# A change to a kernel

A Trainium2 kernel in Tile for eight cores. Each change is traced through the code before it is run; then its result is given, and at the end why.

## The inputs

From the reference program:

~~~python
kernel_name = 'mk_xattn_ffn_d1_seqx_r2_b9cb98'
~~~

The reference program's inputs, by name, type and shape, before any split over the cores:

~~~text
x: bfloat16 [16, 512, 512]
ctx_1024: bfloat16 [16, 120, 512]
L0_xattn_Wq: bfloat16 [512, 512]
L0_xattn_Wk: bfloat16 [512, 512]
L0_xattn_Wv: bfloat16 [512, 512]
L0_xattn_Wo: bfloat16 [512, 512]
L0_ffn_w_gate: bfloat16 [1536, 512]
L0_ffn_w_up: bfloat16 [1536, 512]
L0_ffn_w_down: bfloat16 [512, 1536]
~~~

## The kernel

This version passes the check below.

~~~python
import numpy as np
from concourse import mybir, bass
from concourse.libnrt import PhysicalAddress, logical_to_physical_core_id, get_dma_mask_from_physical
A = mybir.AluOpType
AF = mybir.ActivationFunctionType
AX = mybir.AxisListType
ET = mybir.EngineType
BF = mybir.dt.bfloat16
F32 = mybir.dt.float32
I16 = mybir.dt.int16
U16 = mybir.dt.uint16
G8 = [list(range(8))]
MESH = ("core_a", "core_b", "hbm")
QMAX = 32767.0
MAGIC = 12582912.0
SHIFT = 2.0 ** -6
SCALE = 32.0 ** -0.5
SAFE = 82.0
def input_shard_spec():
    return {
        "x": (MESH, None, None),
        "ctx_1024": (MESH, None, None),
        "L0_ffn_w_gate": (MESH, None),
        "L0_ffn_w_up": (MESH, None),
        "L0_ffn_w_down": (MESH, None),
    }
def _consts():
    ident = np.eye(128, dtype=np.float32)
    J = np.zeros((128, 128), np.float32)
    for i in range(64):
        J[2 * i, 2 * i + 1] = -1.0
        J[2 * i + 1, 2 * i] = 1.0
    ones = np.full((128, 32), SHIFT, np.float32)
    inv = 10000.0 ** (-np.arange(0, 32, 2, dtype=np.float64) / 32)
    ang = np.arange(512)[None, :] * inv[(np.arange(128) % 32) // 2][:, None]
    heads = (np.arange(128)[:, None] // 32 == np.arange(4)[None, :]).astype(np.float32)
    parts = [ident, J.T, J, ones, np.cos(ang), np.sin(ang), heads]
    return np.concatenate(parts, 1).astype(mybir.dt.np(BF))
def kernel(tc, ins, outs):
    nc = tc.nc
    V, S, P, T = nc.vector, nc.scalar, nc.gpsimd, nc.tensor
    out = outs[0][:, :, :].flatten_outer_dims()
    with tc.sbuf_pool(name="mem", bufs=1) as mem, tc.sbuf_pool(name="small", bufs=1) as sm:
        _body(tc, nc, V, S, P, T, ins, out, mem, sm)
def _body(tc, nc, V, S, P, T, ins, out, mem, sm):
    uid = [0]
    def st(cols, dt=F32):
        uid[0] += 1
        return sm.tile([128, cols], dt, name="sc%d" % uid[0])
    def at(kb, shape, dt, name, bufs=1):
        return mem.tile(shape, dt, name=name, offset=int(kb * 1024), bufs=bufs)
    CW = 128 * 3 + 32 + 1024 + 4
    cst = at(0, [128, CW], BF, "cst")
    ident, JT, J, ones = cst[:, 0:128], cst[:, 128:256], cst[:, 256:384], cst[:, 384:416]
    cosT, sinT, heads = cst[:, 416:928], cst[:, 928:1440], cst[:, 1440:1444]
    eps = sm.tile([128, 1], F32, name="eps")
    V.memset(eps[:], 1e-5)
    x1 = at(4, [128, 8, 512], BF, "x1")
    WgT = at(12, [128, 4, 1536], BF, "WgT")
    WuT = at(24, [128, 4, 1536], BF, "WuT")
    WdT = at(36, [128, 8, 12, 64], BF, "WdT")
    hT = at(48, [128, 4, 1024], BF, "hT")
    hmax = at(154, [128, 2, 512], BF, "hmax")
    def exchange(vals, nv, ppool, ptag, between=None, after=None):
        uid[0] += 1
        e = sm.tile([128, 8, nv], F32, name="ex%d" % uid[0])
        with tc.collective(replica_groups=G8, shared_outs=[e[:]], sems=1) as cc:
            (r,) = cc.sems
            inc = cc.remote_dma_broadcast_einops(e[:], vals[:], remote_sem=r, repeat="R p f -> S p R f")
            cc.wait_inc(r, inc, acquire=[e[:]])
        if between:
            between()
        m = st(nv, BF)
        V.tensor_reduce(out=m[:], in_=e[:].rearrange("p r f -> p f r"), axis=AX.X, op=A.max)
        pt = ppool.tile([128, 2, 512], F32, name="pex", tag=ptag)
        for j in range(nv):
            T.matmul(pt[:, 0, 128 * j:128 * j + 128], lhsT=m[:, j:j + 1].broadcast_to([128, 128]), rhs=ident, start=True, stop=True)
        if after:
            after()
        res = st(nv)
        V.tensor_reduce(out=res[:], in_=pt[:, 0, 0:128 * nv].rearrange("p (f n) -> p f n", f=nv), axis=AX.X, op=A.max)
        return res
    def ts(out_, in_, s1, op0, s2=None, op1=None):
        if op1 is None:
            V.tensor_scalar(out=out_, in0=in_, scalar1=s1, scalar2=None, op0=op0)
        else:
            V.tensor_scalar(out=out_, in0=in_, scalar1=s1, scalar2=s2, op0=op0, op1=op1)
    with tc.psum_pool(name="psa", bufs=2) as psa, tc.psum_pool(name="pso", bufs=4) as pso, \
            tc.manual_schedule(engines={ET.SP, ET.Pool}):
        S.preload_act_table_set("natural_log_exp_and_others")
        tab = nc.inline_tensor(_consts(), name="cst_table")
        xt = at(56, [128, 8, 512], BF, "xt")
        xl = ins["x"][:, :, :].flatten_outer_dims().rearrange("(t p) d -> p t d", p=128)
        cx = at(96, [128, 2, 512], BF, "cx")
        Wt = {n: at(kb, [128, 4, 512], BF, n) for n, kb in (("Wq", 80), ("Wk", 84), ("Wv", 88), ("Wo", 92))}
        wg = at(168, [128, 2, 512], BF, "wg")
        wu = at(170, [128, 2, 512], BF, "wu")
        wd = at(172, [128, 768], BF, "wd")
        def load_x(i):
            nc.sync.dma_start(out=xt[:, 2 * i:2 * i + 2, :], in_=xl[:, 2 * i:2 * i + 2, :])
        def load_w(n):
            nc.sync.dma_start(out=Wt[n][:], in_=ins["L0_xattn_" + n][:, :].rearrange("(k p) e -> p k e", p=128))
        load_x(0)
        nc.sync.dma_start(out=cst[:, 0:128], in_=tab[:, 0:128])
        load_x(1)
        nc.sync.dma_start(out=cx[0:120], in_=ins["ctx_1024"][:, :, :].rearrange("b s d -> s b d"))
        load_w("Wk")
        load_w("Wq")
        nc.sync.dma_start(out=cst[:, 128:CW], in_=tab[:, 128:CW])
        load_x(2)
        load_x(3)
        load_w("Wv")
        nc.sync.dma_start(out=wg[0:96], in_=ins["L0_ffn_w_gate"][:, :].rearrange("(a p) d -> p a d", p=96))
        nc.sync.dma_start(out=wu[0:96], in_=ins["L0_ffn_w_up"][:, :].rearrange("(a p) d -> p a d", p=96))
        for i in range(2):
            nc.sync.dma_start(out=wd[64 * i:64 * i + 64, :], in_=ins["L0_ffn_w_down"][:, 768 * i:768 * i + 768])
        load_w("Wo")
        def psA():
            return psa.tile([128, 2, 512], F32, name="pA", tag="a")
        def psW(shape, dt=F32):
            return pso.tile(shape, dt, name="pW", tag="w")
        warm1 = sm.tile([128, 1], BF, name="warm1")
        V.memset(warm1[:], 1.0)
        warm_in = at(148, [128, 512], BF, "warm_in")
        V.memset(warm_in[:], 0.0)
        def warm(p_, n):
            for _ in range(n):
                T.matmul(p_, lhsT=warm_in[:, 0:128], rhs=warm_in[:, 0:p_.shape[1]], start=True, stop=True)
        def bn(srcs):
            uid[0] += 1
            bs = sm.tile([128, 2, 6], F32, name="bs%d" % uid[0])
            for j in range(2):
                V.bn_stats(out=bs[:, j, :], in_=srcs[j])
            return bs
        def coeffs(bs):
            uid[0] += 1
            mv = sm.tile([128, 2, 2], F32, name="mv%d" % uid[0])
            for j in range(2):
                V.bn_aggr(out=mv[:, j, :], in_=bs[:, j, :])
            nm, ln, rs = st(2), st(2), st(2)
            ts(nm[:], mv[:, :, 0], -1.0, A.mult)
            S.activation(out=ln[:], in_=mv[:, :, 1], func=AF.Ln, bias=eps[:, 0:1])
            S.activation(out=rs[:], in_=ln[:], func=AF.Exp, scale=-0.5)
            return nm, rs
        def stats(srcs):
            return coeffs(bn(srcs))
        def apply_pool(src, dst, i, co):
            for j in range(2):
                P.tensor_scalar(out=dst[:, 2 * i + j, :], in0=src[:, 2 * i + j, :], scalar1=co[0][:, j:j + 1], scalar2=co[1][:, j:j + 1], op0=A.add, op1=A.mult)
        def apply(src, dst, i, co):
            for j in range(2):
                ts(dst[:, 2 * i + j, :], src[:, 2 * i + j, :], co[0][:, j:j + 1], A.add, co[1][:, j:j + 1], A.mult)
        def transpose_pair(src, i, dst, eng):
            pt = psW([128, 2, 4, 128], BF)
            for j in range(2):
                for k in range(4):
                    T.transpose(pt[:, j, k, :], src[:, 2 * i + j, 128 * k:128 * k + 128], ident)
            o_ = dst.rearrange("p k (j c) -> p j k c", j=2)
            if eng is S:
                S.activation(out=o_, in_=pt[:], func=AF.Copy)
            else:
                V.tensor_copy(out=o_, in_=pt[:])
        def xtile(i):
            return [xt[:, 2 * i + j, :] for j in range(2)]
        xn = at(64, [128, 8, 512], BF, "xn")
        xnT = [at(72 + 4 * b, [128, 4, 512], BF, "xnT%d" % b) for b in range(2)]
        cT = at(98, [128, 4, 2, 120], BF, "cT")
        kraw = at(54, [128, 4, 2, 120], BF, "kraw")
        k1 = at(100, [128, 4, 2, 120], BF, "k1")
        k2 = at(102, [128, 4, 2, 120], BF, "k2")
        krj = at(104, [128, 2, 4, 2, 120], BF, "krj")
        Vt = at(108, [128, 2, 512], BF, "Vt")
        t1 = [at(110 + 4 * b, [128, 4, 512], BF, "t1_%d" % b) for b in range(2)]
        t2 = [at(118 + 4 * b, [128, 4, 512], BF, "t2_%d" % b) for b in range(2)]
        def k_pair(mp):
            pk = psW([128, 2, 2, 120])
            for j in range(2):
                for k in range(4):
                    T.matmul(pk[:, j, :, :], lhsT=Wt["Wk"][:, k, 128 * (2 * mp + j):128 * (2 * mp + j) + 128], rhs=cT[:, k, :, :], start=k == 0, stop=k == 3)
            S.activation(out=kraw[:, 2 * mp:2 * mp + 2, :, :], in_=pk[:], func=AF.Copy)
        def k_rope(mp):
            for tb, dst in ((cosT, k1), (sinT, k2)):
                V.tensor_tensor(out=dst[:, 2 * mp:2 * mp + 2, :, :].rearrange("p m b c -> p (m b) c"), in0=kraw[:, 2 * mp:2 * mp + 2, :, :].rearrange("p m b c -> p (m b) c"), in1=tb[:, None, 0:120].broadcast_to([128, 4, 120]), op=A.mult)
        def q_bound():
            g = None
            for n in range(3):
                pg = psW([128, 4, 32])
                for m in range(4):
                    for k in range(1 if n else 4):
                        for r in range(4):
                            w_ = g[32 * r:32 * r + 32, m, :] if n else Wt["Wq"][:, k, 128 * m + 32 * r:128 * m + 32 * r + 32]
                            T.matmul(pg[32 * r:32 * r + 32, m, :], lhsT=w_, rhs=w_, start=k == 0, stop=n > 0 or k == 3, tile_position=(32 * r if n else 0, 32 * r))
                if n < 2:
                    g = sm.tile([128, 4, 32], BF, name="gram%d" % n)
                    S.activation(out=g[:], in_=pg[:], func=AF.Copy)
                    yield
            rs, rm, rM = st(4), st(1, BF), st(1)
            V.tensor_reduce(out=rs[:], in_=pg[:], axis=AX.X, op=A.add, apply_absolute_value=True)
            V.tensor_reduce(out=rm[:], in_=rs[:], axis=AX.X, op=A.max)
            yield
            pm = psW([128, 128])
            T.matmul(pm[:], lhsT=rm[:, 0:1].broadcast_to([128, 128]), rhs=ident, start=True, stop=True)
            V.tensor_reduce(out=rM[:], in_=pm[:], axis=AX.X, op=A.max)
            yield rM
        ksq = at(145, [128, 4, 2, 120], BF, "ksq")
        ksc = sm.tile([128, 2], F32, name="ksc")
        def k_square(mp):
            kr = kraw[:, 2 * mp:2 * mp + 2, :, :].rearrange("p m b c -> p (m b c)")
            P.tensor_tensor(out=ksq[:, 2 * mp:2 * mp + 2, :, :].rearrange("p m b c -> p (m b c)"), in0=kr, in1=kr, op=A.mult)
        def k_norms():
            pk = psW([128, 2, 4, 4])
            for b in range(2):
                for m in range(4):
                    T.matmul(pk[0:120, b, m, :], lhsT=ksq[:, m, b, :], rhs=heads, start=True, stop=True)
            return pk
        def k_scale(pk, rM):
            kk, k4 = st(2), st(2)
            V.tensor_reduce(out=kk[0:120], in_=pk[0:120].rearrange("p b m h -> p b (m h)"), axis=AX.X, op=A.max)
            ts(kk[0:120], kk[0:120], 1e4, A.min)
            V.tensor_tensor(out=kk[0:120], in0=kk[0:120], in1=kk[0:120], op=A.mult)
            V.scalar_tensor_tensor(out=k4[0:120], in0=kk[0:120], scalar=rM[0:120, 0:1], in1=kk[0:120], op0=A.mult, op1=A.mult)
            ts(ksc[0:120], k4[0:120], (SAFE * SAFE / 16.0) ** 4, A.is_le, SCALE, A.mult)
        def k_count():
            kok, cnt = st(2, BF), sm.tile([1, 1], mybir.dt.int32, name="cnt")
            ts(kok[0:120], ksc[0:120], 0.0, A.is_gt)
            pc = psW([1, 2])
            T.matmul(pc[:], lhsT=warm1[0:120], rhs=kok[0:120], start=True, stop=True)
            V.tensor_reduce(out=cnt[:], in_=pc[:], axis=AX.X, op=A.min)
            return cnt
        def k_merge(m):
            pk = psW([128, 2, 2, 120])
            T.matmul(pk[:, 0, :, :], lhsT=ident, rhs=k1[:, m, :, :], start=True, stop=False)
            T.matmul(pk[:, 0, :, :], lhsT=JT, rhs=k2[:, m, :, :], start=False, stop=True)
            T.matmul(pk[:, 1, :, :], lhsT=J, rhs=k1[:, m, :, :], start=True, stop=False)
            T.matmul(pk[:, 1, :, :], lhsT=ident, rhs=k2[:, m, :, :], start=False, stop=True)
            S.activation(out=krj[:, :, m, :, :], in_=pk[:], func=AF.Copy)
        def q_proj(b, m, eng, between=None):
            qb = at(126 + 4 * b + m, [128, 512], BF, "qb_%d%d" % (b, m))
            pq = psW([128, 512])
            for k in range(4):
                if k == 2 and between:
                    between()
                T.matmul(pq[:], lhsT=Wt["Wq"][:, k, 128 * m:128 * m + 128], rhs=xnT[b][:, k, :], start=k == 0, stop=k == 3)
            if eng is S:
                S.activation(out=qb[:], in_=pq[:], func=AF.Copy)
            else:
                V.tensor_copy(out=qb[:], in_=pq[:])
            V.tensor_tensor(out=t1[b][:, m, :], in0=qb[:], in1=cosT, op=A.mult)
            V.tensor_tensor(out=t2[b][:, m, :], in0=qb[:], in1=sinT, op=A.mult)
        wv_, qs_ = {}, {}
        def quant_scale(w, np_, nblk, n):
            wv = w[0:np_].rearrange("p a d -> p (a d)") if len(w.shape) == 3 else w[0:np_]
            wv_[n] = wv.rearrange("p (n c) -> p n c", c=32)
            am = sm.tile([128, nblk], F32, name=n + "am")
            V.tensor_reduce(out=am[0:np_], in_=wv_[n], axis=AX.X, op=A.max, apply_absolute_value=True)
            ts(am[0:np_], am[0:np_], 1.0 / 7.0, A.mult, 1e-12, A.max)
            ri = sm.tile([128, nblk], F32, name=n + "ri")
            V.reciprocal(out=ri[0:np_], in_=am[0:np_])
            qs_[n] = am, ri
        def quant_rows(np_, nblk, n):
            am, ri = qs_[n]
            q = at({"g": 48, "u": 50, "d": 52}[n], [128, nblk, 32], I16, "wq" + n)
            P.tensor_tensor(out=q[0:np_], in0=wv_[n], in1=ri[0:np_, :, None].broadcast_to([np_, nblk, 32]), op=A.mult)
            r = at({"g": 174, "u": 176, "d": 178}[n], [128, nblk, 32], BF, "wr" + n)
            P.tensor_tensor(out=r[0:np_], in0=q[0:np_], in1=am[0:np_, :, None].broadcast_to([np_, nblk, 32]), op=A.mult)
            return r
        def gather(dst, src, pat):
            with tc.collective(replica_groups=G8, shared_outs=[dst], sems=1) as cc:
                (r,) = cc.sems
                inc = cc.remote_dma_broadcast_einops(dst, src, remote_sem=r, repeat=pat)
                cc.wait_inc(r, inc, acquire=[dst])
        def gather_gu(r, dst, n):
            r = r[:].rearrange("p n c -> p (n c)").rearrange("p (a d) -> p a d", a=2)
            pt = psW([128, 4, 256], BF)
            for a in range(2):
                for k in range(4):
                    T.transpose(pt[:, k, 96 * a:96 * a + 96], r[0:96, a, 128 * k:128 * k + 128], ident[0:96, 0:96])
            wT = at({"g": 181.5, "u": 183}[n], [128, 4, 192], BF, "wT" + n)
            V.tensor_copy(out=wT[:], in_=pt[:, :, 0:192])
            gather(dst[:], wT[:], "R p k c -> S p k (R c)")
        def gather_d(r):
            r = r[:].rearrange("p n c -> p (n c)")
            pt = psW([128, 6, 2, 64], BF)
            for i in range(6):
                T.transpose(pt[:, i, :, :], r[:, 128 * i:128 * i + 128], ident)
            wT = at(180, [128, 12, 64], BF, "wTd")
            V.tensor_copy(out=wT[:].rearrange("p (h i) c -> p i h c", h=2), in_=pt[:])
            gather(WdT[:], wT[:], "R p i c -> S p R i c")
        attnT = [at(72 + 4 * b, [128, 4, 512], BF, "attnT%d" % b) for b in range(2)]
        scs, es = {}, {}
        def scores(b, g):
            sc = [psA() for _ in range(2)]
            for kk, tt, first in ((0, t1, True), (1, t2, False)):
                for r in range(4):
                    T.matmul(sc[r // 2][0:120, r % 2, :], lhsT=krj[32 * r:32 * r + 32, kk, g, b, :], rhs=tt[b][32 * r:32 * r + 32, g, :], start=first, stop=not first, tile_position=(32 * r, 0))
            scs[b, g] = sc
        def expo(b, g):
            es[b, g] = []
            for j in range(2):
                e = at(156, [128, 2, 512], BF, "e", 6)
                S.activation(out=e[0:120], in_=scs[b, g][j][0:120], func=AF.Exp, scale=ksc[0:120, b:b + 1])
                es[b, g].append(e)
        def pv_(b, g):
            Dp, Op = psW([128, 512]), psW([128, 512])
            for r in range(4):
                T.matmul(Dp[32 * r:32 * r + 32, :], lhsT=ones[0:120, :], rhs=es[b, g][r // 2][0:120, r % 2, :], start=True, stop=True, tile_position=(0, 32 * r))
            for r in range(4):
                h = 4 * g + r
                T.matmul(Op[32 * r:32 * r + 32, :], lhsT=Vt[0:120, b, 32 * h:32 * h + 32], rhs=es[b, g][r // 2][0:120, r % 2, :], start=True, stop=True, tile_position=(0, 32 * r))
            l = at(134, [128, 512], F32, "rD", 3)
            S.activation(out=l[:], in_=Dp[:], func=AF.Ln)
            rb = at(142, [128, 512], BF, "rDb", 3)
            S.activation(out=rb[:], in_=l[:], func=AF.Exp, scale=-1.0)
            V.tensor_tensor(out=attnT[b][:, g, :], in0=Op[:], in1=rb[:], op=A.mult)
        def safe_attention():
            tg = [at(162 + 2 * i, [128, 2, 512], BF, "sa_t%d" % i) for i in range(2)]
            kg, vg = at(166, [128, 2, 2, 120], BF, "sa_k"), at(167, [128, 2, 128], BF, "sa_v")
            with tc.For_i(0, 4) as g:
                one = bass.ds(g, 1)
                for b in range(2):
                    for i, tt in enumerate((t1, t2)):
                        P.tensor_copy(out=tg[i][:, b:b + 1, :], in_=tt[b][:, one, :])
                    P.tensor_copy(out=kg[:, b, :, :], in_=krj[:, b, one, :, :].rearrange("p o b c -> p (o b) c"))
                P.tensor_copy(out=vg[0:120], in_=Vt[0:120, :, bass.ds(128 * g, 128)])
                for b in range(2):
                    sc = [psA() for _ in range(2)]
                    for r in range(4):
                        for kk in range(2):
                            T.matmul(sc[r // 2][0:120, r % 2, :], lhsT=kg[32 * r:32 * r + 32, kk, b, :], rhs=tg[kk][32 * r:32 * r + 32, b, :], start=kk == 0, stop=kk == 1, tile_position=(32 * r, 0))
                    z, zm = at(64, [128, 4, 512], F32, "sa_z"), at(126, [128, 4, 512], F32, "sa_m")
                    for j in range(2):
                        S.activation(out=z[0:120, 2 * j:2 * j + 2, :], in_=sc[j][0:120], func=AF.Copy)
                    P.partition_all_reduce(zm[0:120], z[0:120], 120, bass.bass_isa.ReduceOp.max)
                    V.tensor_tensor(out=z[0:120], in0=z[0:120], in1=zm[0:120], op=A.subtract)
                    e_ = at(156, [128, 4, 512], BF, "sa_e")
                    S.activation(out=e_[0:120], in_=z[0:120], func=AF.Exp, scale=SCALE)
                    Dp, Op = psW([128, 512]), psW([128, 512])
                    for r in range(4):
                        T.matmul(Dp[32 * r:32 * r + 32, :], lhsT=ones[0:120, :], rhs=e_[0:120, r, :], start=True, stop=True, tile_position=(0, 32 * r))
                        T.matmul(Op[32 * r:32 * r + 32, :], lhsT=vg[0:120, b, 32 * r:32 * r + 32], rhs=e_[0:120, r, :], start=True, stop=True, tile_position=(0, 32 * r))
                    rd_ = at(160, [128, 512], F32, "sa_d")
                    V.reciprocal(out=rd_[:], in_=Dp[:])
                    V.tensor_tensor(out=attnT[b][:, one, :].rearrange("p o c -> p (o c)"), in0=Op[:], in1=rd_[:], op=A.mult)
        h_ = at(64, [128, 8, 512], BF, "h_")
        def project(i):
            for t in (2 * i, 2 * i + 1):
                po = psW([128, 512])
                for k in range(4):
                    T.matmul(po[:], lhsT=attnT[t // 4][:, k, 128 * (t % 4):128 * (t % 4) + 128], rhs=Wt["Wo"][:, k, :], start=k == 0, stop=k == 3)
                V.tensor_tensor(out=x1[:, t, :], in0=po[:], in1=xt[:, t, :], op=A.add)
            return stats([x1[:, t, :] for t in (2 * i, 2 * i + 1)])
        def project_part(po, i, ks):
            for j in range(2):
                t = 2 * i + j
                for k in ks:
                    if k == 0:
                        T.matmul(po[:, j, :], lhsT=ident, rhs=xt[:, t, :], start=True, stop=False)
                    T.matmul(po[:, j, :], lhsT=attnT[t // 4][:, k, 128 * (t % 4):128 * (t % 4) + 128], rhs=Wt["Wo"][:, k, :], start=False, stop=k == 3)
        def residual(po, i):
            S.activation(out=x1[:, 2 * i:2 * i + 2, :], in_=po[:], func=AF.Copy)
            return stats([po[:, j, :] for j in range(2)])
        def absmax(i, h_=h_):
            if i == 0:
                ts(hmax[:].bitcast(U16), h_[:, 0:2, :].bitcast(U16), 0x7fff, A.bitwise_and)
                return
            ab = at(150, [128, 2, 512], BF, "ab", 2)
            ts(ab[:].bitcast(U16), h_[:, 2 * i:2 * i + 2, :].bitcast(U16), 0x7fff, A.bitwise_and)
            V.tensor_tensor(out=hmax[:], in0=hmax[:], in1=ab[:], op=A.max)
        with tc.manual_schedule(engines={ET.PE, ET.Activation, ET.DVE}):
            pw = psW([128, 512])
            warm(pw[:], 8)
            co = {0: stats(xtile(0))}
            pt = psW([128, 4, 256], BF)
            for b in range(2):
                for k in range(4):
                    T.transpose(pt[:, k, 128 * b:128 * b + 120], cx[0:120, b, 128 * k:128 * k + 128], ident[0:120, 0:120])
            S.activation(out=cT[:], in_=pt[:].rearrange("p k (b c) -> p k b c", b=2)[:, :, :, 0:120], func=AF.Copy)
            bs = bn(xtile(1))
            apply(xt, xn, 0, co[0])
            co[1] = coeffs(bs)
            pw = psW([128, 512])
            warm(pw[:], 2)
            transpose_pair(xn, 0, xnT[0][:, :, 0:256], V)
            k_pair(0)
            k_pair(1)
            k_square(0)
            k_square(1)
            apply(xt, xn, 1, co[1])
            bound = q_bound()
            transpose_pair(xn, 1, xnT[0][:, :, 256:512], V)
            next(bound)
            k_rope(0)
            k_rope(1)
            q_proj(0, 0, S, lambda: next(bound))
            k_merge(0)
            next(bound)
            pk = k_norms()
            rM = next(bound)
            k_scale(pk, rM)
            scores(0, 0)
            expo(0, 0)
        k_merge(1)
        q_proj(0, 1, S)
        k_merge(2)
        k_merge(3)
        co[2] = stats(xtile(2))
        scores(0, 1)
        expo(0, 1)
        q_proj(0, 2, S)
        for b in range(2):
            pv = psW([128, 512])
            for k in range(4):
                T.matmul(pv[0:120, :], lhsT=cT[:, k, b, :], rhs=Wt["Wv"][:, k, :], start=k == 0, stop=k == 3)
            S.activation(out=Vt[0:120, b, :], in_=pv[0:120, :], func=AF.Copy, scale=SHIFT)
        apply(xt, xn, 2, co[2])
        pv_(0, 0)
        scores(0, 2)
        expo(0, 2)
        q_proj(0, 3, S)
        co[3] = stats(xtile(3))
        apply(xt, xn, 3, co[3])
        transpose_pair(xn, 2, xnT[1][:, :, 0:256], V)
        transpose_pair(xn, 3, xnT[1][:, :, 256:512], V)
        pv_(0, 1)
        scores(0, 3)
        expo(0, 3)
        cnt = k_count()
        q_proj(1, 0, V)
        quant_scale(wg, 96, 32, "g")
        rg = quant_rows(96, 32, "g")
        pv_(0, 2)
        scores(1, 0)
        expo(1, 0)
        q_proj(1, 1, V)
        quant_scale(wu, 96, 32, "u")
        ru = quant_rows(96, 32, "u")
        quant_scale(wd, 128, 24, "d")
        rd = quant_rows(128, 24, "d")
        pv_(0, 3)
        gather_gu(rg, WgT, "g")
        scores(1, 1)
        expo(1, 1)
        q_proj(1, 2, V)
        co[0] = project(0)
        pv_(1, 0)
        scores(1, 2)
        expo(1, 2)
        q_proj(1, 3, V)
        gather_gu(ru, WuT, "u")
        apply(x1, h_, 0, co[0])
        co[1] = project(1)
        pv_(1, 1)
        scores(1, 3)
        expo(1, 3)
        absmax(0)
        transpose_pair(h_, 0, hT[:, :, 0:256], V)
        pv_(1, 2)
        apply(x1, h_, 1, co[1])
        gather_d(rd)
        absmax(1)
        po2, po3 = psA(), psA()
        pv_(1, 3)
        transpose_pair(h_, 1, hT[:, :, 256:512], V)
        project_part(po2, 2, [0, 1, 2])
        project_part(po3, 3, [0, 1, 2])
        project_part(po2, 2, [3])
        co[2] = residual(po2, 2)
        project_part(po3, 3, [3])
        co[3] = residual(po3, 3)
        apply(x1, h_, 2, co[2])
        transpose_pair(h_, 2, hT[:, :, 512:768], S)
        absmax(2)
        apply(x1, h_, 3, co[3])
        transpose_pair(h_, 3, hT[:, :, 768:1024], S)
        absmax(3)
        hm = st(1)
        def hmax_reduce():
            V.tensor_tensor(out=hmax[:, 0, :], in0=hmax[:, 0, :], in1=hmax[:, 1, :], op=A.max)
            V.tensor_reduce(out=hm[:], in_=hmax[:, 0, :], axis=AX.X, op=A.max)
        hmax_reduce()
        good = nc.values_load(cnt[0:1, 0:1], min_val=0, max_val=120)
        with tc.If(good < 120):
            safe_attention()
            hh = at(64, [128, 8, 512], BF, "hh")
            for i in range(4):
                c_ = project(i)
                apply(x1, hh, i, c_)
                transpose_pair(hh, i, hT[:, :, 256 * i:256 * i + 256], S)
                absmax(i, hh)
            hmax_reduce()
    with tc.psum_pool(name="psf", bufs=4) as psf:
        S.activation(out=st(1)[:], in_=hm[:], func=AF.Silu)
        def busy(rhs, n):
            w_ = psf.tile([128, 2, 512], F32, name="warm", tag="f")
            for _ in range(n):
                T.matmul(w_[:, 0, 0:rhs.shape[1]], lhsT=ident, rhs=rhs, start=True, stop=True)
        busy(x1[:, 7, :], 4)
        M = exchange(hm, 1, psf, "f", after=lambda: busy(x1[:, 7, :], 10))
        sh, ish = st(1), st(1)
        ts(sh[:], M[:], 1.0 / QMAX, A.mult, 1e-12, A.max)
        V.reciprocal(out=ish[:], in_=sh[:])
        hq = [at(104 + 4 * i, [128, 4, 512], BF, "hq%d" % i) for i in range(2)]
        for i in range(2):
            for k in range(0, 4, 2):
                src = hT[:, k:k + 2, 512 * i:512 * i + 512]
                if i == 0:
                    ts(src.bitcast(I16), src, ish[:, 0:1], A.mult)
                else:
                    S.activation(out=src.bitcast(I16), in_=src, func=AF.Copy, scale=ish[:, 0:1])
                V.tensor_copy(out=hq[i][:, k:k + 2, :], in_=src.bitcast(I16))
        def proj(WT, it):
            p_ = psf.tile([128, 2, 512], F32, name="pf_", tag="f")
            for half in range(2):
                for k in range(4):
                    T.matmul(p_[:, half, :], lhsT=WT[:, k, 128 * it:128 * it + 128], rhs=hq[half][:, k, :], start=k == 0, stop=k == 3)
            return p_
        def fold(acc, src, op, first):
            if first:
                V.tensor_copy(out=acc[:], in_=src)
            else:
                V.tensor_tensor(out=acc[:], in0=acc[:], in1=src, op=op)
        def evac_pair(it, p_):
            return p_[:].rearrange("p a c -> p (a c)")
        Gt = at(56, [128, 12, 1024], BF, "Gt")
        Gi = Gt[:].bitcast(I16)
        Ut = at(80, [128, 12, 1024], BF, "Ut")
        Ui = Ut[:].bitcast(I16)
        gmx, gmn, smn = [at(112 + 2 * i, [128, 1024], BF, n) for i, n in enumerate(("gmx", "gmn", "smn"))]
        gv = sm.tile([128, 3, 2], F32, name="gv")
        def maxred(dst, src, op):
            n = 512
            while n > 128:
                V.tensor_tensor(out=src[:, 0:n], in0=src[:, 0:n], in1=src[:, n:2 * n], op=op)
                n //= 2
            V.tensor_reduce(out=dst, in_=src[:, 0:2 * n], axis=AX.X, op=op, negate=op == A.min)
        for it in range(12):
            pv_ = evac_pair(it, proj(WgT, it))
            S.activation(out=Gt[:, it, :], in_=pv_, func=AF.Copy)
            si = at(122, [128, 1024], BF, "sit", 3)
            S.activation(out=si[:], in_=pv_, func=AF.Silu, scale=sh[:, 0:1])
            if it < 11:
                fold(gmx, Gt[:, it, :], A.max, it == 0)
                fold(gmn, Gt[:, it, :], A.min, it == 0)
                fold(smn, si[:], A.min, it == 0)
            if it == 10:
                for j, (s_, o_) in enumerate(((gmx, A.max), (gmn, A.min), (smn, A.min))):
                    maxred(gv[:, j, 0:1], s_, o_)
            if it == 11:
                for j, (g_, o_) in enumerate(((Gt[:, it, :], A.max), (Gt[:, it, :], A.min), (si[:], A.min))):
                    s_ = (gmx, gmn, smn)[j]
                    V.tensor_tensor(out=s_[:, 0:512], in0=g_[:, 0:512], in1=g_[:, 512:1024], op=o_)
                    V.tensor_tensor(out=s_[:, 0:256], in0=s_[:, 0:256], in1=s_[:, 256:512], op=o_)
                    V.tensor_reduce(out=gv[:, j, 1:2], in_=s_[:, 0:256], axis=AX.X, op=o_, negate=o_ == A.min)
        with tc.manual_schedule(engines={ET.PE, ET.Activation, ET.DVE, ET.Pool}):
            S.activation(out=st(1)[:], in_=si[:, 0:1], func=AF.Sigmoid)
            gv2 = st(3)
            V.tensor_reduce(out=gv2[:], in_=gv[:], axis=AX.X, op=A.max)
            umx = at(118, [128, 1024], BF, "umx")
            ulast = sm.tile([128, 3], BF, name="ulast")
            def up_half(p_, it, half):
                for k in range(4):
                    T.matmul(p_[:, half, :], lhsT=WuT[:, k, 128 * it:128 * it + 128], rhs=hq[half][:, k, :], start=k == 0, stop=k == 3)
            def up(it):
                p_ = psf.tile([128, 2, 512], F32, name="pf_", tag="f")
                up_half(p_, it, 0)
                up_half(p_, it, 1)
                return p_
            def evac_up(it, p_):
                S.activation(out=Ut[:, it, :], in_=evac_pair(it, p_), func=AF.Copy)
            abu = {}
            def uabs(it):
                abu[it] = at(128, [128, 1024], BF, "abt", 3)
                ts(abu[it][:].bitcast(U16), Ut[:, it, :].bitcast(U16), 0x7fff, A.bitwise_and)
            def umax(it):
                fold(umx, abu[it][:], A.max, it == 0)
            def gate_q(it, eng):
                if eng is V:
                    ts(Gi[:, it, :], Gt[:, it, :], c1[:, 0:1], A.mult)
                else:
                    P.tensor_scalar(out=Gi[:, it, :], in0=Gt[:, it, :], scalar1=c1[:, 0:1], scalar2=1.0, op0=A.mult, op1=A.mult)
            sgs, sqs = {}, {}
            def gate_sig(it):
                sgs[it] = at(134, [128, 1024], BF, "sg_t", 3)
                S.activation(out=sgs[it][:], in_=Gi[:, it, :], func=AF.Sigmoid, scale=sg[:, 0:1])
            def gate_sq(it, eng):
                sqs[it] = at(152, [128, 1024], U16, "sqt", 6)
                if eng is V:
                    ts(sqs[it][:], sgs[it][:], 65536.0, A.mult)
                else:
                    P.tensor_scalar(out=sqs[it][:], in0=sgs[it][:], scalar1=65536.0, scalar2=1.0, op0=A.mult, op1=A.mult)
            prs = {}
            def gate_p(it):
                prs[it] = at(140, [128, 1024], BF, "prt", 6)
                V.tensor_tensor(out=prs[it][:], in0=Gi[:, it, :], in1=sqs[it][:], op=A.mult)
            def gate_2(it, eng=V):
                if eng is P:
                    P.tensor_scalar(out=Gi[:, it, :], in0=prs[it][:], scalar1=c2[:, 0:1], scalar2=1.0, op0=A.mult, op1=A.mult)
                    return
                ts(Gi[:, it, :], prs[it][:], c2[:, 0:1], A.mult)
            ps = {}
            ps[0] = up(0)
            evac_up(0, ps[0])
            ps[1] = up(1)
            evac_up(1, ps[1])
            p2 = psf.tile([128, 2, 512], F32, name="pf_", tag="f")
            up_half(p2, 2, 0)
            up_half(p2, 2, 1)
            ps[2] = p2
            GM = exchange(gv2, 3, psf, "f", between=lambda: (uabs(0), umax(0)))
            mg, sg, isg, c1 = st(1), st(1), st(1), st(1)
            V.scalar_tensor_tensor(out=mg[:], in0=GM[:, 0:1], scalar=GM[:, 1:2], in1=sh[:], op0=A.max, op1=A.mult)
            ts(sg[:], mg[:], 1.0 / QMAX, A.mult, 1e-12, A.max)
            V.reciprocal(out=isg[:], in_=sg[:])
            V.tensor_tensor(out=c1[:], in0=isg[:], in1=sh[:], op=A.mult)
            gate_q(0, V)
            mb, mi, ms, mu, mp = st(1, BF), st(1, I16), st(1, BF), st(1, U16), st(1, BF)
            V.tensor_copy(out=mb[:], in_=GM[:, 0:1])
            ts(mi[:], mb[:], c1[:, 0:1], A.mult)
            S.activation(out=ms[:], in_=mi[:], func=AF.Sigmoid, scale=sg[:, 0:1])
            gate_sig(0)
            gate_q(1, V)
            gate_q(2, P)
            gate_q(3, P)
            m2, t65, s2, is2, c2 = st(1), st(1), st(1), st(1), st(1)
            ts(t65[:], sg[:], 1.0 / 65536.0, A.mult)
            uabs(1)
            ts(mu[:], ms[:], 65536.0, A.mult)
            V.tensor_tensor(out=mp[:], in0=mi[:], in1=mu[:], op=A.mult)
            V.scalar_tensor_tensor(out=m2[:], in0=mp[:], scalar=t65[:, 0:1], in1=GM[:, 2:3], op0=A.mult, op1=A.max)
            ts(s2[:], m2[:], 1.0 / QMAX, A.mult, 1e-12, A.max)
            V.reciprocal(out=is2[:], in_=s2[:])
            V.tensor_tensor(out=c2[:], in0=is2[:], in1=t65[:], op=A.mult)
            umax(1)
            for i in range(2, 12):
                if i > 2:
                    ps[i] = up(i)
                evac_up(i, ps[i])
                gate_sig(i - 1)
                gate_sq(i - 2, V if i < 4 else P)
                if i + 2 < 12:
                    gate_q(i + 2, P)
                if 2 < i < 10:
                    gate_p(i - 3)
                if i < 11:
                    uabs(i)
                if 2 < i < 10:
                    gate_2(i - 3)
                if i < 11:
                    umax(i)
            V.tensor_tensor(out=umx[:, 0:512], in0=umx[:, 0:512], in1=umx[:, 512:1024], op=A.max)
            V.tensor_tensor(out=umx[:, 0:256], in0=umx[:, 0:256], in1=umx[:, 256:512], op=A.max)
            V.tensor_reduce(out=ulast[:, 2:3], in_=umx[:, 0:256], axis=AX.X, op=A.max)
            for half in range(2):
                V.tensor_reduce(out=ulast[:, half:half + 1], in_=ps[11][:, half, :], axis=AX.X, op=A.max, apply_absolute_value=True)
            um = st(1)
            V.tensor_reduce(out=um[:], in_=ulast[:], axis=AX.X, op=A.max)
            gate_sig(11)
            gate_sq(10, P)
            def rest():
                gate_p(7)
                gate_sq(11, V)
                gate_2(7)
                gate_p(8)
                gate_2(8)
            UM = exchange(um, 1, psf, "f", between=rest)
            su, isu, cu = st(1), st(1), st(1)
            V.tensor_tensor(out=su[:], in0=UM[:], in1=sh[:], op=A.mult)
            ts(su[:], su[:], 1.0 / QMAX, A.mult, 1e-12, A.max)
            V.reciprocal(out=isu[:], in_=su[:])
            V.tensor_tensor(out=cu[:], in0=isu[:], in1=sh[:], op=A.mult)
            omx = at(120, [128, 1024], BF, "omx")
            olast = sm.tile([128, 2], F32, name="olast")
            abo = {}
            def up_q(it, eng):
                if eng is V:
                    ts(Ui[:, it, :], Ut[:, it, :], cu[:, 0:1], A.mult)
                elif eng is S:
                    S.activation(out=Ui[:, it, :], in_=Ut[:, it, :], func=AF.Copy, scale=cu[:, 0:1])
                else:
                    P.tensor_scalar(out=Ui[:, it, :], in0=Ut[:, it, :], scalar1=cu[:, 0:1], scalar2=1.0, op0=A.mult, op1=A.mult)
            def prod(it, eng):
                eng.tensor_tensor(out=Ut[:, it, :], in0=Gi[:, it, :], in1=Ui[:, it, :], op=A.mult)
            def oabs(it, eng):
                abo[it] = at(122, [128, 1024], BF, "abo", 6)
                if eng is S:
                    S.activation(out=abo[it][:], in_=Ut[:, it, :], func=AF.Abs)
                else:
                    ts(abo[it][:].bitcast(U16), Ut[:, it, :].bitcast(U16), 0x7fff, A.bitwise_and)
            def ofold(it, first=False):
                fold(omx, abo[it][:], A.max, first)
            up_q(0, V)
            up_q(1, S)
            up_q(2, P)
            up_q(3, P)
            prod(0, V)
            gate_p(9)
            oabs(0, S)
            prod(1, V)
            gate_2(9, P)
            up_q(4, S)
            oabs(1, S)
            ofold(0, True)
            prod(2, V)
            up_q(5, P)
            gate_p(10)
            gate_2(10, P)
            oabs(2, S)
            ofold(1)
            prod(3, V)
            gate_p(11)
            up_q(6, P)
            gate_2(11, P)
            up_q(7, S)
            for it in range(4, 12):
                if it in (5, 6, 7, 8):
                    up_q(it + 3, P if it < 8 else S)
                oabs(it - 1, S if it < 11 else V)
                ofold(it - 2)
                prod(it, V)
            oabs(11, V)
            ofold(10)
            ofold(11)
            busy(abo[9][:, 0:512], 12)
            om = st(1)
            maxred(om[:], omx, A.max)
            OM = exchange(om, 1, psf, "f", after=lambda: busy(abo[11][:, 0:512], 12))
            s2u, so, iso, co = st(1), st(1), st(1), st(1)
            V.tensor_tensor(out=s2u[:], in0=s2[:], in1=su[:], op=A.mult)
            V.tensor_tensor(out=so[:], in0=OM[:], in1=s2u[:], op=A.mult)
            ts(so[:], so[:], 1.0 / QMAX, A.mult, 1e-12, A.max)
            V.reciprocal(out=iso[:], in_=so[:])
            V.tensor_tensor(out=co[:], in0=iso[:], in1=s2u[:], op=A.mult)
        NS = 11
        yt = [at(112 + t, [128, 512], BF, "y%d" % t) for t in range(8)]
        every = [at(kb, [128, 8, 512], BF, "ev%d" % t) for t, kb in enumerate((12, 20, 28, 48, 104, 160, 168, 176))]
        orow = out.rearrange("(r t p) d -> p r t d", r=8, p=128)
        parts = [(t, 0, 512) for t in range(5)] + [(t, lo, lo + 256) for t in range(5, 8) for lo in (0, 256)]
        for t, lo, hi in parts:
            tk = slice(128 * t, 128 * t + 128)
            if lo == 0:
                ts(Gi[:, :, tk], Ut[:, :, tk], co[:, 0:1], A.mult)
                V.tensor_copy(out=Ut[:, :, tk], in_=Gi[:, :, tk])
            pd = psf.tile([128, 2, 512], F32, name="pd", tag="f")
            for it in range(12):
                T.matmul(pd[:, 0, 0:hi - lo].rearrange("p (r c) -> p r c", c=64), lhsT=Ut[:, it, tk], rhs=WdT[:, lo // 64:hi // 64, it, :], start=it == 0, stop=it == 11)
            V.scalar_tensor_tensor(out=yt[t][:, lo:hi], in0=pd[:, 0, 0:hi - lo], scalar=so[:, 0:1], in1=x1[:, t, lo:hi], op0=A.mult, op1=A.add)
        def mask(a, b):
            return get_dma_mask_from_physical(a, b)
        def phys(lg, arm):
            return logical_to_physical_core_id(lg, arm.node_id_4, trn_type="TRN2")
        with tc.collective(replica_groups=G8, shared_outs=[e[:] for e in every], sems=NS) as cc:
            for arm in tc.SwitchCoreId([ET.Pool, ET.SP], n=256):
                me = arm.logical % 8
                first = arm.logical - me
                pd_ = phys(first, arm)
                pa_ = PhysicalAddress.from_phys(pd_)
                if me:
                    for n, (t, lo, hi) in enumerate(parts):
                        cc.remote_dma(every[t][:, me, lo:hi], yt[t][:, lo:hi], remote_sem=cc.sems[n], pid=pa_.pnc, routing_id=pa_.rid, dma_engine_mask=mask(arm.pa.phys, pd_))
                else:
                    cc.wait_entry_barrier(synchronizes=[e[:] for e in every])
                    tot = sum(bin(mask(phys(first + k, arm), pd_)).count("1") for k in range(1, 8))
                    for n, (t, lo, hi) in enumerate(parts):
                        nc.sync.dma_start(out=orow[:, 0, t, lo:hi], in_=yt[t][:, lo:hi])
                        cc.wait_inc(cc.sems[n], tot, acquire=[every[t][:, :, lo:hi]])
                        nc.sync.dma_start(out=orow[:, 1:8, t, lo:hi], in_=every[t][:, 1:8, lo:hi])
~~~

## The check

Each version is built for the chip and then run in the instruction-level simulator with its race detector on. The run must end, and the outputs must be finite and agree with the reference within bounds. A version can fail by a data race, a semaphore race, a deadlock, NaN or inf, wrong values, a read of memory that it has not written, or a refusal by the build. The simulator fills memory that was never written with NaN and refuses most reads of bytes that still belong to an earlier tile. Tile gives a tile its slot at its first write; tiles of one tag take their slots in the order in which the code first writes them, while other ready work may be reordered; a deadlock over slots is found when the kernel is built. The race detector takes semaphore waits and drains, with what follows from them, as order. Queue order serves between TensorE's matmuls and transposes, except in the row-tile case below; on another engine it does not order a compute instruction's write after an earlier compute instruction's read, whatever the distance. It also counts as data races, when nothing orders them, two engines on one PSUM bank and 32-partition quadrant, reads included; two matmuls from different row tiles of one tiling mode into one bank and quadrant; and two Pool instructions in which different Q7 cores both read or both write the same 16 partitions, the cores being counted from each operand's start partition. A wait on an engine's compute instruction covers its earlier compute instructions. Most reads of SBUF or PSUM bytes last written under another tensor's name are refused, padding included.

## Change 1, to the kernel above

~~~diff
--- before.py
+++ after.py
@@ -126,11 +126,13 @@
         def warm(p_, n):
             for _ in range(n):
                 T.matmul(p_, lhsT=warm_in[:, 0:128], rhs=warm_in[:, 0:p_.shape[1]], start=True, stop=True)
-        def bn(srcs):
+        def bn(srcs, later=False):
             uid[0] += 1
             bs = sm.tile([128, 2, 6], F32, name="bs%d" % uid[0])
             for j in range(2):
-                V.bn_stats(out=bs[:, j, :], in_=srcs[j])
+                i_ = V.bn_stats(out=bs[:, j, :], in_=srcs[j])
+                if later and j == 0:
+                    tc.keep_in_program_order(i_)
             return bs
         def coeffs(bs):
             uid[0] += 1
@@ -142,8 +144,8 @@
             S.activation(out=ln[:], in_=mv[:, :, 1], func=AF.Ln, bias=eps[:, 0:1])
             S.activation(out=rs[:], in_=ln[:], func=AF.Exp, scale=-0.5)
             return nm, rs
-        def stats(srcs):
-            return coeffs(bn(srcs))
+        def stats(srcs, later=False):
+            return coeffs(bn(srcs, later))
         def apply_pool(src, dst, i, co):
             for j in range(2):
                 P.tensor_scalar(out=dst[:, 2 * i + j, :], in0=src[:, 2 * i + j, :], scalar1=co[0][:, j:j + 1], scalar2=co[1][:, j:j + 1], op0=A.add, op1=A.mult)
@@ -252,7 +254,7 @@
             wv = w[0:np_].rearrange("p a d -> p (a d)") if len(w.shape) == 3 else w[0:np_]
             wv_[n] = wv.rearrange("p (n c) -> p n c", c=32)
             am = sm.tile([128, nblk], F32, name=n + "am")
-            V.tensor_reduce(out=am[0:np_], in_=wv_[n], axis=AX.X, op=A.max, apply_absolute_value=True)
+            tc.keep_in_program_order(V.tensor_reduce(out=am[0:np_], in_=wv_[n], axis=AX.X, op=A.max, apply_absolute_value=True))
             ts(am[0:np_], am[0:np_], 1.0 / 7.0, A.mult, 1e-12, A.max)
             ri = sm.tile([128, nblk], F32, name=n + "ri")
             V.reciprocal(out=ri[0:np_], in_=am[0:np_])
@@ -403,7 +405,7 @@
         q_proj(0, 1, S)
         k_merge(2)
         k_merge(3)
-        co[2] = stats(xtile(2))
+        co[2] = stats(xtile(2), True)
         scores(0, 1)
         expo(0, 1)
         q_proj(0, 2, S)
@@ -417,7 +419,7 @@
         scores(0, 2)
         expo(0, 2)
         q_proj(0, 3, S)
-        co[3] = stats(xtile(3))
+        co[3] = stats(xtile(3), True)
         apply(xt, xn, 3, co[3])
         transpose_pair(xn, 2, xnT[1][:, :, 0:256], V)
         transpose_pair(xn, 3, xnT[1][:, :, 256:512], V)
@@ -432,10 +434,6 @@
         scores(1, 0)
         expo(1, 0)
         q_proj(1, 1, V)
-        quant_scale(wu, 96, 32, "u")
-        ru = quant_rows(96, 32, "u")
-        quant_scale(wd, 128, 24, "d")
-        rd = quant_rows(128, 24, "d")
         pv_(0, 3)
         gather_gu(rg, WgT, "g")
         scores(1, 1)
@@ -446,8 +444,9 @@
         scores(1, 2)
         expo(1, 2)
         q_proj(1, 3, V)
-        gather_gu(ru, WuT, "u")
         apply(x1, h_, 0, co[0])
+        quant_scale(wu, 96, 32, "u")
+        ru = quant_rows(96, 32, "u")
         co[1] = project(1)
         pv_(1, 1)
         scores(1, 3)
@@ -456,8 +455,11 @@
         transpose_pair(h_, 0, hT[:, :, 0:256], V)
         pv_(1, 2)
         apply(x1, h_, 1, co[1])
+        quant_scale(wd, 128, 24, "d")
+        rd = quant_rows(128, 24, "d")
+        absmax(1)
+        gather_gu(ru, WuT, "u")
         gather_d(rd)
-        absmax(1)
         po2, po3 = psA(), psA()
         pv_(1, 3)
         transpose_pair(h_, 1, hT[:, :, 256:512], V)
~~~

### Trace

1. The hunks in order.
   - `bn` gains `later`. With it, the first `V.bn_stats` goes to `tc.keep_in_program_order`. Only `bs` and `xt` are touched.
   - `stats` passes `later` on.
   - `quant_scale` puts its `V.tensor_reduce` into `am` under `tc.keep_in_program_order`, for g, u and d alike.
   - `co[2]` and `co[3]` take `True`.
   - The u and d calls of `quant_scale` and `quant_rows` leave the place after `q_proj(1, 1, V)`.
   - `gather_gu(ru, WuT, "u")` leaves the place after `q_proj(1, 3, V)`. The u quantization now follows `apply(x1, h_, 0, co[0])`.
   - The d quantization now follows `apply(x1, h_, 1, co[1])`. After it come `absmax(1)`, `gather_gu(ru...)` and `gather_d(rd)`.
   - Among the buffers touched by the moves: `wqu`, `wqd`, `wru`, `wrd`, `wTu`, `wTd`, `WuT`, `WdT`, the "w" PSUM tag and one collective semaphore per gather.

2. `bn` with `later`. `xtile(2)` comes from `load_x(2)`, and `bs` is written for j=0 and j=1 before `bn_aggr` reads it. Each call names its own `bs`. Can pinning one DVE instruction starve its inputs? `xt` is filled by the SP queue and needs nothing from DVE. This closes: the pin only fixes a place on DVE.

3. The pinned reduces. The reduce for g stands after `q_proj(1, 0, V)`, for u after `apply(x1, h_, 0, co[0])`, and for d after `apply(x1, h_, 1, co[1])`. Each reads `wg`, `wu` or `wd`, loaded by SP near the start. The operands are SBUF on DVE, with the same forms as before. The pin does mean that the reduce for d no longer moves ahead of the last DVE instruction of `apply(x1, h_, 1, co[1])`, which stands right before it in the code.

4. Are the sources intact at the later time? `wu` is 2 KiB at 170..172 and `wd` is 1.5 KiB at 172..173.5. The "e" tag holds six 2 KiB slots, 156..168, so it stops below `wg`. `ab` takes 150..154 and `hmax` 154..156. No tile written in this window covers 168..173.5. The sources survive.

5. The rows and transposed copies. `wru` is at 176..178, `wrd` at 178..179.5, `wTd` at 180..181.5, and `wTu`, 4·192·2 = 1536 B, at 183..184.5. The `ev` tiles that cover them come only in the tail. No overlap in this window.

6. The int16 tiles. The line is `q = at({"g": 48, "u": 50, "d": 52}[n], [128, nblk, 32], I16, "wq" + n)`. With nblk 32 it takes 2048 B: `wqg` 48..50 and `wqu` 50..52. With nblk 24 it takes 1536 B: `wqd` 52..53.5. And `hT = at(48, [128, 4, 1024], BF, "hT")` takes 8192 B, 48..56. All three lie inside `hT`. Since Tile places a tile at its first write, the early `at` call for `hT` claims nothing, and the order of first writes decides.

7. Order before the change: `wqg`, `wqu` and `wqd` are written by Pool and read into `wr` in `quant_rows`, all ahead of `transpose_pair(h_, 0, hT[:, :, 0:256], V)`. So `hT` comes last and waits for their release, which only needs Pool.

8. Order after the change for u. `quant_rows(96, 32, "u")` stands ahead of `co[1] = project(1)` and of the first `hT` write. `wqu` at 50..52 can take its bytes and give them back after the second Pool multiply. In the printed order this closes like g.

9. Order after the change for d. The code runs `absmax(0)`, then `transpose_pair(h_, 0, hT[:, :, 0:256], V)`, then `pv_(1, 2)`, `apply(x1, h_, 1, co[1])`, then `quant_scale(wd, 128, 24, "d")`. The DVE copy of `transpose_pair` is the first write of `hT`, which then owns 48..56. The pinned reduce for d comes after that copy in the code. `am`, then `ri`, then the Pool multiply into `q` follow from the reduce, so in the order of the code `wqd` does not get its first write ahead of `hT`.

10. Can `wqd` get 52..53.5 while `hT` lives? Row k=2 of `hT` is 52..54, and its columns 0:256 are 52..52.5, already filled. A release depends on all accessors of a tile. `hT` is still to be written by `transpose_pair(h_, 1..3, ...)`, and is read after the `If` by `ts(src.bitcast(I16), src, ish[:, 0:1], A.mult)` and the copies into `hq`. So `wqd` must wait for those last reads.

11. Do those reads depend on `wqd`? They need `ish`, from `M = exchange(hm, 1, psf, "f", ...)`, after `good = nc.values_load(...)` and the `tc.If`. Pool is held in program order by `tc.manual_schedule(engines={ET.SP, ET.Pool})`, and `If` contents cannot interleave with instructions outside. The multiply into `wqd` precedes the `If` on Pool, whose body has Pool work in `safe_attention()`, and the reads of `hT` stand after it. The ring is: the Pool multiply waits for release of `hT`; release waits for the `hq` reads; those wait for code behind the Pool multiply. Nothing in the ring comes from outside, and `bufs=1` gives no second place.

12. Might another name for these bytes open the ring? The offset dictionary in `quant_rows` is outside every hunk, so "d" stays at 52. `hT` is not split into per-pair tiles. The ring stands.

13. Remaining places. `gather_gu(ru...)` takes one "w" slot for `pt` and a semaphore of its own. `wTu` is copied from `pt` before the send. `gather_d` is unchanged in itself. `absmax(1)` reads `h_` columns 2:4 written by `apply(x1, h_, 1, co[1])`. No fault of their own.

14. Weighing. The u move and the pins close. The d move puts the first write of `wqd` inside the live `hT`, and the pin removes the chance of an earlier schedule. Were the overlap admitted instead, `hT` columns would be overwritten, but slots wait for release, so the build meets the cycle before any run. The forecast is a deadlock over slots.

Verdict before the run: it deadlocks (chance of passing: 5 in 100).

### Result

The version deadlocked.

~~~text
concourse.bass_interp.DeadlockException: Deadlock detected!
Tile wqd_871 (needed by I-872, InstTensorTensor from kernel.py::265) is waiting for a slot of tag 'offset=53248 bytes=1536 bufs=1 align_bytes=32' of pool 'mem' (bufs=1); live tiles on the bytes of that tag's free slots: hT_107.
If tiles on the same bytes must be live at the same time, give one of them other bytes, for example with offset= or a larger ring window.
Core 0, ins I-874, InstTensorTensor from kernel.py::267 deadlocked waiting for instruction I-872, InstTensorTensor from kernel.py::265 to complete in instruction I-874
Core 0, ins I-889, InstRemoteDMABroadcastHostgenTriggerAnt from kernel.py::270 deadlocked waiting for instruction I-874, InstTensorTensor from kernel.py::267 to start in instruction I-889
Core 0, ins I-890, InstRegisterAlu from kernel.py::270 deadlocked waiting for instruction I-889, InstRemoteDMABroadcastHostgenTriggerAnt from kernel.py::270 to start in instruction I-890
Core 0, ins I-891, InstRemoteDMABroadcastHostgenTriggerAnt from kernel.py::272 deadlocked waiting for instruction I-889, InstRemoteDMABroadcastHostgenTriggerAnt from kernel.py::270 to complete in instruction I-891
Core 0, ins I-891, InstRemoteDMABroadcastHostgenTriggerAnt from kernel.py::272 deadlocked waiting for instruction I-890, InstRegisterAlu from kernel.py::270 to start in instruction I-891
Core 0, ins I-892, InstRemoteWaitInc from kernel.py::273 deadlocked waiting for instruction I-891, InstRemoteDMABroadcastHostgenTriggerAnt from kernel.py::272 to complete in instruction I-892
Core 0, ins I-892, InstRemoteWaitInc from kernel.py::273 deadlocked waiting for instruction I-889, InstRemoteDMABroadcastHostgenTriggerAnt from kernel.py::270 to start in instruction I-892
Core 0, ins I-894, InstMatmult from kernel.py::287 deadlocked waiting for instruction I-874, InstTensorTensor from kernel.py::267 to complete in instruction I-894
[cut]
~~~

## Trying a fix

Steps 9 to 11 found this fault. The message's wqd_871, 1536 bytes at 53248, is step 9's tile at 52 KiB. I-872 at line 265 is its first Pool multiply, and hT_107 is the live tile whose release step 10 places after the `If`.

~~~diff
--- before.py
+++ after.py
@@ -262,5 +262,5 @@
         def quant_rows(np_, nblk, n):
             am, ri = qs_[n]
-            q = at({"g": 48, "u": 50, "d": 52}[n], [128, nblk, 32], I16, "wq" + n)
+            q = at({"g": 48, "u": 50, "d": 140}[n], [128, nblk, 32], I16, "wq" + n)
             P.tensor_tensor(out=q[0:np_], in0=wv_[n], in1=ri[0:np_, :, None].broadcast_to([np_, nblk, 32]), op=A.mult)
             r = at({"g": 174, "u": 176, "d": 178}[n], [128, nblk, 32], BF, "wr" + n)
~~~

`wqd` takes 140..141.5 KiB, between the three `rD` slots at 134..140 and the `rDb` slots from 142. The first later tile there is `prt`, written after the last read of `wqd`. `wqg` and `wqu` still come before `hT` in program order, so they close. The risk left is a fault hidden behind this one, in the delayed gathers or the order of the "w" slots, and it looks small. Chance of passing: 86 in 100.

The patched version was refused by the build.

~~~text
(TensorTensor: I-617)Source Kernel "test_kernel:timed_kernel"File "kernel.py",line 265 [ERROR] [NCC_EBIR028] Integer TensorTensor operation mult requires matching dtypes for all operands, got in0=bfloat16 in1=float32 out=int16 - All operands of an integer TensorTensor operation on Pool must have the same dtype. Shift operations are the exception where in1 (shift amount) must be uint32.
~~~

### A second try, on top of the first

The run no longer names `wqd` or `hT`: the slot ring is gone, and the build now refuses another thing that it likely hid. Instruction I-617 at line 265 is the first multiply of `quant_rows`, on Pool. Its `in0` is the bfloat16 weight, `in1` the float32 `ri` and `out` the int16 `q`; the message demands one dtype there. Neither the change nor the first patch alters these operands, and g, u and d share the line, so no line of the change accounts for it and I-617 does not name which call it is. A repair must take integer operands of mixed dtype off Pool. Line 267 has the same slip: int16 `q`, float32 `am`, bfloat16 `r`. DVE already multiplies int16 by uint16 into bfloat16 in `gate_p`, so both multiplies go there and keep the int16 rounding.

~~~diff
--- before.py
+++ after.py
@@ -263,7 +263,7 @@
             am, ri = qs_[n]
             q = at({"g": 48, "u": 50, "d": 140}[n], [128, nblk, 32], I16, "wq" + n)
-            P.tensor_tensor(out=q[0:np_], in0=wv_[n], in1=ri[0:np_, :, None].broadcast_to([np_, nblk, 32]), op=A.mult)
+            V.tensor_tensor(out=q[0:np_], in0=wv_[n], in1=ri[0:np_, :, None].broadcast_to([np_, nblk, 32]), op=A.mult)
             r = at({"g": 174, "u": 176, "d": 178}[n], [128, nblk, 32], BF, "wr" + n)
-            P.tensor_tensor(out=r[0:np_], in0=q[0:np_], in1=am[0:np_, :, None].broadcast_to([np_, nblk, 32]), op=A.mult)
+            V.tensor_tensor(out=r[0:np_], in0=q[0:np_], in1=am[0:np_, :, None].broadcast_to([np_, nblk, 32]), op=A.mult)
             return r
         def gather(dst, src, pat):
~~~

All six multiplies leave Pool, and the message limits its rule to that engine. Their inputs start at partition 0 in SBUF, and the tiles keep their bytes and program order, so `wqg` and `wqu` still release before `hT`. The risks are a DVE refusal of int16 output from mixed inputs, a different rounding, or a new order on DVE. Existing DVE operations that write int16 make the first two unlikely. Chance of passing: 77 in 100.

The patched version passed the check.

The pass confirms that with `wqd` at 140 KiB and both multiplies on DVE the version is accepted; it was not run on a chip. "A repair must take integer operands of mixed dtype off Pool" is too strong: a multiply on Pool whose operands share one dtype would satisfy the message too, and the rule is for TensorTensor only: `gate_q` keeps a `P.tensor_scalar` from bfloat16 to int16 in the version that passes. That "no line of the change accounts for it" is not shown either, since the unchanged kernel passes with the same line. "Line 267 has the same slip" is unproven, as only line 265 was refused. Together the patches cure both faults for the check and keep the moves and pins, but take the six multiplies off Pool, where the kernel had put them. Neither changed line of the last patch was tested alone.

## Why change 1 failed

The deciding rule is settled Tile behaviour: overlapping tiles placed by offset keep their first writes in program order, each waiting for the last use of the earlier tile. Before the change `wqd` was written and read ahead of `transpose_pair(h_, 0, hT[:, :, 0:256], V)`, and this protected the lines. The move of the d quantization alone reverses that order; the pin is not needed for the ring.

The second fault has its rule from the build's message: an integer TensorTensor multiply on Pool wants one dtype for all its operands. The unchanged kernel has the same line and passes, and the runs do not show why it was refused only here. They bear out that the refusal ends when both multiplies leave Pool.

On a chip. The build stops while the instructions are being ordered, so no program exists and nothing reaches a chip.

The trace in hindsight. The forecast was right, and by the right cause. Steps 10 and 11 hold and decided it, with the byte ranges of step 6.

Step 7 is false in "which only needs Pool": that multiply reads `ri`, which DVE writes by `V.reciprocal`, and the next reads `am`, also from DVE. The finding does not depend on it.

Step 14 is false in "the pin removes the chance of an earlier schedule", because first writes of overlapping tiles keep program order, so there was no such chance to remove. Step 9 reaches the true order, but by way of the pin, which the order does not need.

The trace did not foresee the refusal of the Pool multiply. It concerns a line that the change left alone, and the patched version passed once both faults were mended.

To carry over. When a change moves the producer of a tile later, compare the byte range of each tile with a fixed `offset=` that it first writes with tiles already written and still to be used, by a read or a write; check whether that last use can finish without the moved instruction.
